# A change to a kernel

A Trainium2 kernel in raw Bass. Each change is traced through the code before it is run; then its result is given, and at the end why.

## The inputs

The reference program's inputs, by name, type and shape:

~~~text
L0_attn_x: float32 [4, 512, 128]
L0_attn_ln_g: float32 [128]
L0_attn_ln_b: float32 [128]
L0_attn_mh_g: float32 [8, 64]
L0_attn_mh_b: float32 [8, 64]
L0_attn_W_up_l: float32 [256, 128]
L0_attn_b_up_l: float32 [256]
L0_attn_W_up_r: float32 [512, 128]
L0_attn_b_up_r: float32 [512]
L0_attn_W_down: float32 [128, 512]
L0_attn_b_down: float32 [128]
L0_attn_conv_w: float32 [4]
L0_attn_conv_b: float32 []
L0_attn_W_skip: float32 [512, 256]
L0_attn_b_skip: float32 [512]
L0_attn_W_i: float32 [8, 256]
L0_attn_b_i: float32 [8]
L0_attn_W_f: float32 [8, 256]
L0_attn_b_f: float32 [8]
L0_attn_W_o: float32 [512, 256]
L0_attn_b_o: float32 [512]
L0_attn_W_q: float32 [512, 256]
L0_attn_b_q: float32 [512]
L0_attn_W_k: float32 [512, 256]
L0_attn_b_k: float32 [512]
L0_attn_W_v: float32 [512, 256]
L0_attn_b_v: float32 [512]
L0_ffn_w_router: float32 [128, 8]
L0_ffn_w1: float32 [8, 128, 512]
L0_ffn_b1: float32 [8, 512]
L0_ffn_w2: float32 [8, 512, 128]
L0_ffn_b2: float32 [8, 128]
~~~

## The kernel

This version passes the check below. Parts that the changes do not touch are left out, as marked.

~~~python
import math
from contextlib import ExitStack
import concourse.bass as bass
from concourse import mybir
F32 = mybir.dt.float32
F32R = mybir.dt.float32r
BF16 = mybir.dt.bfloat16
I32 = mybir.dt.int32
U32 = mybir.dt.uint32
ALU = mybir.AluOpType
ACT = mybir.ActivationFunctionType
AX_X = mybir.AxisListType.X
P = 128
D = 128
NT = 16
NB = 4
NC = 4
S = NC * P
NE = 8
F = 512
# ... lines 21 to 27 stand in the diff
HID = H * HD
NP_ = H // 2
CAP = 15.0
NEG = -1.0e30
CONST = {}
# ... lines 33 to 46 left out
class Steps:
    def __init__(self, eng, sem):
        self.eng, self.sem, self.base, self.n = eng, sem, 0, 0
    def did(self, ins):
        ins.then_inc(self.sem, 1)
        self.n += 1
    def do(self, ins):
        self.did(ins)
        self.eng.wait_ge(self.sem, self.base + self.n)
    def settle(self):
        self.eng.wait_ge(self.sem, self.base + self.n)
    def loop(self, i, per):
        self.before = self.base + self.n
        self.base, self.n, self.per = self.before + i * per, 0, per
    def looped(self, count):
        assert self.n == self.per, (self.n, self.per)
        self.base, self.n = self.before + count * self.per, 0
def macaron(nc, x, consts, colpack, rowpack, w_router, w1, w2, b2, wul, wult, wurt, wqt, wkt, wskt, wvt, wot,
# ... lines 65 to 72 stand in the diff
        def sem(name):
            return ctx.enter_context(nc.semaphore(name))
        bank = [ctx.enter_context(nc.psum_tensor(f"bank{i}", [P, 512], F32)) for i in range(8)]
        with ExitStack() as first:
            def whole(name, shape):
                return first.enter_context(nc.sbuf_tensor(name, shape, F32))
            W2 = whole("W2", [P, NE, FC, D])
            BROWS = whole("BROWS", [P, 4 * HID])
            WQT, WKT, WSKT = (whole(name, [P, 2, HID]) for name in ("WQT", "WKT", "WSKT"))
            whole("UNDER_WVL", [P, 2 * HID])
            WURT = whole("WURT", [P, HID])
            WCT = whole("WCT", [P, 256])
            whole("UNDER_XTL", [P, 512])
# ... lines 86 to 92 stand in the diff
        WQL, WKL, WSKL = (sb(name, [P, 2, HID], F32R) for name in ("WQL", "WKL", "WSKL"))
        WVL, WOL, WURL = (sb(name, [P, HID], F32R) for name in ("WVL", "WOL", "WURL"))
        WCL = sb("WCL", [P, 256], F32R)
        XTL, XCL = sb("XTL", [P, 512], F32R), sb("XCL", [P, 2, 512], F32R)
        X = sb("X", [P, NT, D])
# ... lines 98 to 100 left out
        W1 = sb("W1", [P, NE, W1C])
        B2 = sb("B2", [P, NE, D])
        WR, WRC = sb("WR", [P, NE]), sb("WRC", [P, NE])
        TZ = sb("TZ", [P, D])
        FOLD = sb("FOLD", [P, 2, D])
# ... lines 106 to 110 left out
        WDT = sb("WDT", [P, FC, D])
# ... lines 112 to 123 left out
            if name in BROW:
                return BROWS[:, BROW[name]:BROW[name] + w]
            return ROWS[:, ROW[name]:ROW[name] + w]
# ... lines 127 to 133 stand in the diff
        LNA = sb("LNA", [P, 8, NT])
        EX = sb("EX", [P, NT, NE])
        OH = sb("OH", [P, NT, NE])
        RT = sb("RT", [P, 8, NT])
        TOTE = sb("TOTE", [P, NE, NT])
        INCL = sb("INCL", [P, NE, NT])
        RK = sb("RK", [P, NT, NE])
        CMP = sb("CMP", [P, NE, NT])
        EB = sb("EB", [P, 8, NE])
        BE = sb("BE", [P, 24, NE])
        EIDF = sb("EIDF", [P, 24])
# ... lines 145 to 159 stand in the diff
        SA = sb("SA", [P, 4, 6])
        LA = sb("LA", [P, 12, 4])
        YH = XNT[:, 0:2, :]
# ... lines 163 to 189 left out
        xn_flat = XN0[:, :, :].rearrange("p t w -> p (t w)")
# ... lines 191 to 202 left out
        OUT = sb("OUT", [P, HID])
        B2R = OUT[:, :].rearrange("p (j d) -> p j d", j=RING)
        OUTT = sb("OUTT", [P, FC, P])
        CREDIT = sb("CREDIT", [1, 13])
# ... lines 207 to 213 stand in the diff
        fill_made, out_stored = sem("fill_made"), sem("out_stored")
        slots_filled = [sem(f"slots_filled_{f}") for f in range(2)]
        dve_step, pool_step = sem("dve_step"), sem("pool_step")
        def per_ffn(name):
            return [sem(f"{name}_{f}") for f in range(2)]
        def per_ffn_ring(name, n=RING):
            return [[sem(f"{name}_{f}_{i}") for i in range(n)] for f in range(2)]
        var_ready, rstd_ready, xn_ready = per_ffn("var_ready"), per_ffn("rstd_ready"), per_ffn("xn_ready")
        shift_ready = per_ffn("shift_ready")
        xt_full, xt_copied, logits_full = per_ffn("xt_full"), per_ffn("xt_copied"), per_ffn("logits_full")
        shifted, exp_ready, onehot_ready = per_ffn("shifted"), per_ffn("exp_ready"), per_ffn("onehot_ready")
        ranks_full, pos_ready, scattered = per_ffn("ranks_full"), per_ffn("pos_ready"), per_ffn("scattered")
        eid_ready, xb_loaded = per_ffn("eid_ready"), per_ffn_ring("xb_loaded")
        xbt_full, xbt_copied, w1_copied = per_ffn("xbt_full"), per_ffn("xbt_copied"), per_ffn("w1_copied")
# ... lines 228 to 234 stand in the diff
        w2_loaded, w_high, w_low = sem("w2_loaded"), sem("w_high"), sem("w_low")
        xt_high, xc_high, xc_low = sem("xt_high"), sem("xc_high"), sem("xc_low")
        a_var, a_rstd, z_ready, u_ready = sem("a_var"), sem("a_rstd"), sem("z_ready"), sem("u_ready")
        ubd_ready = sem("ubd_ready")
        pj_full, pj_free = sem("pj_full"), [sem(f"pj_free_{i}") for i in range(2)]
        tr_full, tr_free = sem("tr_full"), sem("tr_free")
        tanh_ready, xc_ready, rows_ready = sem("tanh_ready"), sem("xc_ready"), sem("rows_ready")
        rth_ready, m3_ready = sem("rth_ready"), sem("m3_ready")
        dm_full, dm_free, st_full, pt_ready = sem("dm_full"), sem("dm_free"), sem("st_full"), sem("pt_ready")
        hv_full, hv_read, cs_ready, qs_ready = sem("hv_full"), sem("hv_read"), sem("cs_ready"), sem("qs_ready")
        cen_ready, sq_ready, hvar_ready = sem("cen_ready"), sem("sq_ready"), sem("hvar_ready")
        hn_ready, outg_ready = sem("hn_ready"), sem("outg_ready")
        PJ = bank[0:2]
        TR, DM = bank[2], bank[3]
        SB = bank[4:6]
        NB_ = bank[6:8]
# ... lines 251 to 253 left out
        TR_USES = ["k0", "k1", "u0", "k2", "u1", "o0", "d0", "k3", "u2", "o1", "d1", "o2", "d2", "o3", "d3"]
# ... lines 255 to 269 left out
        def tr_read_at(b, use):
            return tr_free, tr_at(b, use) + 1
        def tr_full_at(b, use):
            return tr_full, tr_at(b, use)
        block = ctx.enter_context(nc.Block())
        def over_blocks(eng, turn):
            for j in range(RING):
                turn(j, j, 0)
            with eng.Fori(1, NBLK // RING) as n:
                for j in range(RING):
                    turn(RING * n + j, j, n)
            for j in range(NBLK % RING):
                turn(NBLK // RING * RING + j, j, NBLK // RING)
        GROUPS = [[(0, NT // 2), (NT // 2, NT)], [(0, NT - 4), (NT - 4, NT)]]
        TAIL = NBLK // RING * RING
        @block.sync
        def _(sp):
# ... lines 287 to 293 stand in the diff
            sp.dma_start(K[:, FIRST:], consts[:, FIRST:KEPT]).then_inc(consts_loaded, 16)
            sp.dma_start(W1[:, :, :], w1).then_inc(ffn_loaded, 16)
            sp.dma_start(W2[:, :, :, :], w2).then_inc(ffn_loaded, 16)
            sp.dma_start(B2[:, :, :], b2.partition_broadcast(P)).then_inc(ffn_loaded, 16)
            sp.dma_start(slots[1].rearrange("(k p) w -> p k w", p=P), FILL).then_inc(slots_filled[1], 16)
            for f in range(2):
# ... lines 300 to 307 stand in the diff
                    sp.wait_ge(xbt_full[f], k + 1)
                    sp.wait_ge(idx_copied[f], k + 1)
                    load_block(k + RING, j)
                sp.wait_ge(scattered[f], 16 * NT)
                for j in range(RING):
                    load_block(j, j)
                with sp.Fori(0, TAIL // RING - 1) as n:
                    for j in range(RING):
                        turn(RING * n + j, j, n)
                for k in range(TAIL - RING, NBLK):
                    turn(k, k % RING, k // RING)
                for j in range(RING):
# ... lines 320 to 331 stand in the diff
            g = nc.gpsimd
            step = Steps(pool, pool_step)
            step.did(g.memset(MHALF[:, :], -0.5))
            def count(at, pattern, base, per_partition):
                n = math.prod(num for _, num in pattern)
                return g.iota(IO[:, at:at + n], pattern, base=base, channel_multiplier=per_partition,
# ... lines 338 to 345 left out
            step.did(g.memset(FILL, 0.0))
            step.settle()
            def rstd(f, group):
                lo, hi = GROUPS[f][group]
                pool.wait_ge(var_ready[f], group + 1)
                g.tensor_tensor(LNA[:, 5, lo:hi], LNA[:, 4, lo:hi], MHALF[:, lo:hi], ALU.pow).then_inc(rstd_ready[f], 1)
            def token_numbers(f):
                step.do(g.tensor_copy(XN[f][:, :, D], const("token")))
            def ffn(f):
                if f == 0:
                    pool.wait_ge(first_loaded, 32)
                    g.tensor_copy(FILL[:, :, D], const("fill")).then_inc(fill_made, 1)
                    rstd(0, 0)
                rstd(f, 1)
                if f == 0:
                    g.memset(ZB[:, :, :], 1.0)
                    g.memset(VX[:, :, :, :], 1.0).then_inc(cleared, 1)
# ... lines 363 to 378 stand in the diff
                                ALU.pow).then_inc(a_rstd, 1)
            def add_bdown(b):
                pool.wait_ge(u_ready, b + 1)
                g.tensor_tensor(UB[:, :, :], UB[:, :, :],
                                row("bdown", D).unsqueeze(1).to_broadcast([P, 4, D]), ALU.add).then_inc(ubd_ready, 1)
# ... lines 384 to 409 left out
            with pool.Fori(0, NB - 1) as b:
                step.loop(b, 3 * NC)
                sequence(b, False)
            step.looped(NB - 1)
            sequence(NB - 1, True)
            ffn(1)
        @block.scalar
        def _(act):
# ... lines 418 to 425 left out
            def xn_channels(f, q):
                act.wait_ge(xt_full[f], q + 1)
                a.activation(XNT[:, q, :], bank[q % 2][:, :], ACT.Copy).then_inc(xt_copied[f], 1)
            def layer_norm(f, group):
                act.wait_ge(shift_ready[f], group + 1)
                for t in range(*GROUPS[f][group]):
                    a.activation(XN[f][:, t, 0:D], X[:, t, :], ACT.Identity, scale=LNA[:, 5, t:t + 1],
                                 bias=LNA[:, 6, t:t + 1]).then_inc(xn_ready[f], 1)
            def ffn(f):
                for q in range(3 * f, 4):
                    xn_channels(f, q)
                if f == 0:
# ... lines 438 to 444 stand in the diff
                    a.activation(MASKB[:, :], const("mask"), ACT.Copy)
                    act.wait_ge(picks_ready, 1)
                    a.activation(SELQ[:, :, :].rearrange("p c (h s) -> p (c h) s", h=H),
# ... lines 448 to 450 left out
                    a.activation(WCH[:, :], bank[5][:, 0:256], ACT.Copy).then_inc(w_high, 1)
                    act.wait_ge(fold_full, 4)
                    act.wait_ge(skip_bias_ready, 1)
                    for high, i in ((WURH, 6), (WVH, 7), (WOH, 4)):
                        a.activation(high[:, :], bank[i][:, :], ACT.Copy).then_inc(w_high, 1)
                def x_block(k, j):
                    act.wait_ge(xbt_full[f], k + 1)
                    a.activation(XBT[:, j % 2, :], bank[j % 2][:, 0:P], ACT.Copy).then_inc(xbt_copied[f], 1)
                def relu(k, j):
                    act.wait_ge(h_full[f], 2 * k + 1)
                    for c in range(2):
                        ins = a.activation(HT[:, j % 2, c, :], bank[2 + j % 2][:, c * P:(c + 1) * P], ACT.Relu,
                                           bias=W1R[:, j % 2, F + c:F + c + 1])
                    ins.then_inc(relu_act[f], 1)
                def turn(k, j, n):
                    if not (isinstance(k, int) and k + 2 >= NBLK):
                        x_block(k + 2, (j + 2) % RING)
                    if not (isinstance(k, int) and k + 1 >= NBLK):
                        relu(k + 1, (j + 1) % RING)
# ... lines 470 to 476 left out
            def head_silu(b):
                act.wait_ge(xc_ready, b + 1)
                for j in range(2):
                    act.wait_ge(*pj_full_at(b, f"x{j}"))
                    i = pj_bank(f"x{j}")
                    a.activation(YH[:, j, :], PJ[i][:, :], ACT.Identity, scale=0.5, bias=HBX[:, j:j + 1])\
# ... lines 483 to 489 left out
            def head_gates(b):
                act.wait_ge(*pj_full_at(b, "gates"))
                i = pj_bank("gates")
                a.activation(TIF[:, 1, :], PJ[i][:, P:2 * P], ACT.Tanh, scale=1.0 / CAP, bias=BIF[:, 1:2])
                a.activation(TIF[:, 0, :], PJ[i][:, 0:P], ACT.Tanh, scale=1.0 / CAP, bias=BIF[:, 0:1])\
                 .then_inc(pj_free[i], 1)
            def head_qk(b, m):
# ... lines 497 to 499 left out
                a.activation(QKT[:, m, :], PJ[i][:, :], ACT.Identity, bias=col("bq", m)).then_inc(pj_free[i], 1)
            def head_columns(b):
# ... lines 502 to 505 left out
                a.activation(EW[:, :, :], cols[:, 1, :, 0:H], ACT.Exp)
                a.activation(MINB[:, :, :], per_chunk[:, 1], ACT.Copy)
                a.activation(DEC[:, :, :], per_chunk[:, 0], ACT.Exp).then_inc(dm_free, 1)
                act.wait_ge(*dm_read_at(b, "columns"))
            def take(b, c, what):
# ... lines 511 to 515 left out
                elif what == "o":
                    a.activation(OT[:, c % 2, :], PJ[i][:, :], ACT.Tanh, scale=0.5).then_inc(pj_free[i], 1)
                elif what == "r":
                    a.activation(RTH[:, :], PJ[i][:, :], ACT.Tanh, scale=0.5).then_inc(rth_ready, 1)
                else:
                    a.activation(SK[c], PJ[i][:, :], ACT.Copy).then_inc(pj_free[i], 1)
            def decays(b, c, hf):
# ... lines 523 to 525 left out
                for m in range(4):
                    h = 2 * m + hf
                    ins = a.activation(DT[:, hf, m, :], DM[:, m * P:(m + 1) * P], ACT.Exp, bias=AC[:, c, h:h + 1])
                ins.then_inc(dm_free, 1)
            def state_decays(b, c):
# ... lines 531 to 533 left out
                for m in range(4):
                    ins = a.activation(E1[:, m, :], DM[:, m * P:(m + 1) * P], ACT.Exp, bias=MINB[:, c, m:m + 1])
# ... lines 536 to 539 left out
            def out_t(b, c):
                act.wait_ge(*tr_full_at(b, f"o{c}"))
                a.activation(OUTT[:, :, :].rearrange("p m t -> p (m t)"), TR[:, :], ACT.Copy, scale=0.5)\
# ... lines 543 to 591 left out
            def split_weights():
                act.wait_ge(y_full[0], NBLK)
                act.wait_ge(attn_consts, 1)
                act.wait_ge(attn_loaded, 64)
                for high, weights, scale in ((WQH, WQT, 1.0), (WKH, WKT, HD ** -0.5), (WSKH, WSKT, 1.0)):
                    a.activation(high[:, :, :], weights[:, :, :], ACT.Copy, scale=scale).then_inc(w_high, 1)
# ... lines 598 to 611 left out
            with act.Fori(0, NB - 1) as b:
                sequence(b, False)
            sequence(NB - 1, True)
            ffn(1)
        @block.tensor
        def _(pe):
# ... lines 618 to 624 left out
            def xn_channels(f, q):
                if f == 0:
                    pe.wait_ge(x_loaded[q], 16)
                else:
                    pe.wait_ge(*tr_read_at(NB - 1 if q == 3 else NB - 2, "d3"))
                if q >= 2:
                    pe.wait_ge(xt_copied[f], q - 1)
                elif f == 1:
                    pe.wait_ge(*pj_read_at(NB - 1, PJ_USES[NPJ - 2 + q]))
                for j in range(4):
                    ins = t_.transpose(bank[q % 2][:, j * P:(j + 1) * P], X[:, 4 * q + j, :], ident)
                ins.then_inc(xt_full[f], 1)
            def logits(f, q):
                pe.wait_ge(xt_copied[f], q + 1)
                if f == 1:
                    pe.wait_ge(*dm_read_at(NB - 1, DM_USES[-1]))
                else:
                    pe.wait_ge(router_ready, 1)
                for t in range(4 * q, 4 * q + 4):
                    ins = mm(bank[3][:, t * NE:(t + 1) * NE], XNT[:, q, t % 4 * P:(t % 4 + 1) * P], WRC[:, :])
                ins.then_inc(logits_full[f], 1)
            def ffn(f):
                if f == 0:
                    pe.wait_ge(first_loaded, 32)
                    mm(bank[3][:, 2 * P:2 * P + NE], const("ones"), WR[:, :]).then_inc(router_sum, 1)
                for q in range(3 * f, 4):
                    xn_channels(f, q)
                    if q > 3 * f:
                        logits(f, q - 1)
                logits(f, 3)
                pe.wait_ge(onehot_ready[f], 1)
                oh = OH[:, :, :].rearrange("p t e -> p (t e)")
                mm(bank[2][:, 0:P], const("tri"), oh)
                mm(bank[2][:, P:2 * P], const("ones"), oh).then_inc(ranks_full[f], 1)
                if f == 0:
# ... lines 660 to 662 left out
                    for j in range(2):
                        ins = mm(bank[4][:, j * D:(j + 1) * D], WULT[:, 3 + j * P:3 + (j + 1) * P], TZ[:, :])
                    ins.then_inc(fold_full, 1)
                    pe.wait_ge(folds_ready, 2)
                    mm(bank[5][:, 0:256], TZ[:, :], WCT[:, :])
                    mm(bank[6][:, :], TZ[:, :], WURT[:, :], True, False)
                    mm(bank[6][:, :], ident[0:1, :], row("br", HID)[0:1, :], False, True).then_inc(fold_full, 1)
                    pe.wait_ge(folds_ready, 3)
                    for i, w, bias in ((7, WVT, "bv"), (4, WOT, "bo")):
                        for j in range(2):
                            mm(bank[i][:, :], FOLD[:, j, :], w[:, j, :], j == 0, False)
                        mm(bank[i][:, :], ident[0:1, :], row(bias, HID)[0:1, :], False, True).then_inc(fold_full, 1)
                    pe.wait_ge(bif_scaled, 1)
                    for i in range(2):
                        ins = mm(bank[3 - i][:, 2 * P:2 * P + 1], HEADS[32 * i:32 * i + H, :], col("bif", 0, 32 * i, 32 * i + H))
# ... lines 678 to 684 left out
                def turn_x(k, j, n):
                    pe.wait_ge(xb_loaded[f][j], 16 * (n + 1))
                    t_.transpose(bank[j % 2][:, 0:P], XB[:, j, 0:D], ident).then_inc(xbt_full[f], 1)
                def up(k, j):
                    pe.wait_ge(xbt_copied[f], k + 1)
                    pe.wait_ge(w1_copied[f], k + 1)
                    for c in range(FC):
                        ins = mm(bank[2 + j % 2 + 2 * (c // 2)][:, (c % 2) * P:(c % 2 + 1) * P],
# ... lines 693 to 695 left out
                def down(k, j, e):
                    pe.wait_ge(relu_act[f], k + 1)
                    pe.wait_ge(relu_dve[f], k + 1)
                    if not (isinstance(k, int) and k < 2):
                        pe.wait_ge(y_ready[f], k - 1)
                    for c in range(FC):
                        ins = mm(bank[6 + j % 2][:, 0:D], HT[:, j % 2, c, :], W2[:, e, c, :], c == 0, c == FC - 1)
                    ins.then_inc(y_full[f], 1)
                def turn(k, j, n):
                    e = pe.value_load(EID[0:1, bass.ds(k, 1)], min_val=0, max_val=NE - 1)
                    if not (isinstance(k, int) and k + 2 >= NBLK):
                        turn_x(k + 2, (j + 2) % RING, n + (j + 2) // RING)
                    if not (isinstance(k, int) and k + 1 >= NBLK):
                        up(k + 1, (j + 1) % RING)
# ... lines 710 to 730 left out
            def head_x(b):
                pe.wait_ge(*pj_read_at(b, "z"))
                for j in range(2):
                    at = slice(j * P, (j + 1) * P)
                    mm3(pj_wait(b, f"x{j}")[:, :], (WCH[:, at], WCL[:, at]), (XTH[:, :], XTL[:, :]))\
# ... lines 736 to 749 left out
            def head_qk(b, high, low, name, between=None):
                if name == "q":
                    pe.wait_ge(xc_low, b + 1)
                for m in range(4):
# ... lines 754 to 756 left out
                    for j in range(2):
                        at = slice(m * P, (m + 1) * P)
                        ins = mm3(dst[:, :], (high[:, j, at], low[:, j, at]), (XCH[:, j, :], XCL[:, j, :]),
# ... lines 760 to 773 left out
            def project(b, c, what):
                at = slice(c * P, (c + 1) * P)
                if what == "s":
                    parts = [((XCH[:, j, at], XCL[:, j, at]), (WSKH[:, j, :], WSKL[:, j, :])) for j in range(2)]
                else:
                    high, low = {"v": (WVH, WVL), "o": (WOH, WOL), "r": (WURH, WURL)}[what]
                    parts = [((XTH[:, at], XTL[:, at]), (high[:, :], low[:, :]))]
# ... lines 781 to 809 left out
            def from_state(b, c):
# ... lines 811 to 813 left out
                else:
                    pe.wait_ge(*tr_read_at(b, f"u{c - 1}"))
# ... lines 816 to 821 left out
            def to_state(b, c):
                pe.wait_ge(*pj_read_at(b, f"v{c}"))
                pe.wait_ge(*tr_read_at(b, f"k{c}"))
# ... lines 825 to 843 left out
            def down_out(b, c):
                dst = tr_wait(b, f"d{c}")
                for m in range(4):
                    ins = mm(dst[:, 0:D], OUTT[:, m, :], WDT[:, m, :], m == 0, m == 3)
                ins.then_inc(tr_full, 1)
            def chunk(b, c, last):
# ... lines 850 to 886 left out
                if last and c == 3:
                    for q in range(3):
                        logits(1, q)
# ... lines 890 to 923 left out
            with pe.Fori(0, NB - 1) as b:
                sequence(b, False)
            sequence(NB - 1, True)
            ffn(1)
        @block.vector
        def _(dve):
# ... lines 930 to 932 left out
            def bc(ap, shape):
                return ap.unsqueeze(len(ap.shape)).to_broadcast(shape)
            def moments(st, w, n):
                did(v.tensor_tensor(w[:, 0, :], st[:, :, 1], st[:, :, 4], ALU.add))
                did(v.tensor_tensor(w[:, 1, :], st[:, :, 1], st[:, :, 4], ALU.subtract))
                do(v.tensor_tensor(w[:, 2, :], st[:, :, 2], st[:, :, 5], ALU.add))
                did(v.tensor_scalar(w[:, 0, :], w[:, 0, :], 0.5, None, ALU.mult))
                do(v.scalar_tensor_tensor(out=w[:, 1, :], in0=w[:, 1, :], scalar=0.25, in1=w[:, 1, :],
# ... lines 941 to 952 stand in the diff
                    if f == 0 and t % 4 == 0:
                        dve.wait_ge(x_loaded[t // 4], 16)
                    did(v.bn_stats(ST[:, t, :], X[:, t, :]))
                step.settle()
                moments(ST[:, lo:hi, :], LNA[:, :, lo:hi], D)
                v.tensor_scalar(LNA[:, 4, lo:hi], LNA[:, 3, lo:hi], 1e-5, None, ALU.add).then_inc(var_ready[f], 1)
            def router():
                dve.wait_ge(router_sum, 1)
                v.scalar_tensor_tensor(out=WRC[:, :], in0=bank[3][:, 2 * P:2 * P + NE], scalar=-1.0 / D, in1=WR[:, :],
                                       op0=ALU.mult, op1=ALU.add).then_inc(router_ready, 1)
            def shift(f, group):
                lo, hi = GROUPS[f][group]
                dve.wait_ge(rstd_ready[f], group + 1)
                v.scalar_tensor_tensor(out=LNA[:, 6, lo:hi], in0=LNA[:, 0, lo:hi], scalar=-1.0, in1=LNA[:, 5, lo:hi],
                                       op0=ALU.mult, op1=ALU.mult).then_inc(shift_ready[f], 1)
            def ffn(f):
# ... lines 969 to 971 left out
                    layer_moments(0, 0)
                layer_moments(f, 1)
                if f == 0:
# ... lines 975 to 988 stand in the diff
                                        TOTE[:, :, :].rearrange("p e t -> p (e t)"), 0.0, ALU.mult, ALU.add))
                do(v.tensor_tensor(CMP[:, :, :], bc(INCL[:, :, NT - 1], [P, NE, NT]),
                                   const("thr").unsqueeze(1).to_broadcast([P, NE, NT]), ALU.is_gt))
                did(v.tensor_tensor(INCL[:, :, :], INCL[:, :, :], TOTE[:, :, :], ALU.subtract))
                do(v.tensor_reduce(EB[:, 0, :], CMP[:, :, :], AX_X, ALU.add))
                do(v.tensor_tensor_scan(EB[:, 1, :], const("ones")[:, 0:NE], EB[:, 0, :], 0.0, ALU.mult, ALU.add))
                do(v.tensor_tensor(EB[:, 2, :], EB[:, 1, :], EB[:, 0, :], ALU.subtract))
                do(v.scalar_tensor_tensor(out=INCL[:, :, :], in0=bc(EB[:, 2, :], [P, NE, NT]), scalar=float(P),
                                          in1=INCL[:, :, :], op0=ALU.mult, op1=ALU.add))
                do(v.tensor_tensor(RK[:, :, :], bank[2][:, 0:P].rearrange("p (t e) -> p t e", e=NE),
                                   INCL[:, :, :].rearrange("p e t -> p t e"), ALU.add))
# ... lines 1000 to 1017 stand in the diff
                if f == 0:
                    attn_setup()
                dve.wait_ge(ffn_loaded, 48)
                def copy_idx(k, j):
# ... lines 1022 to 1027 stand in the diff
                    if not (isinstance(k, int) and k < 2):
                        dve.wait_ge(relu_act[f], k - 1)
                        dve.wait_ge(relu_dve[f], k - 1)
                    v.tensor_copy(B2R[:, j, :], B2[:, e, :])
                    v.tensor_copy(W1R[:, j % 2, :], W1[:, e, :]).then_inc(w1_copied[f], 1)
                def relu(k, j):
                    dve.wait_ge(h_full[f], 2 * k + 2)
                    for c in range(2):
                        ins = v.tensor_scalar(HT[:, j % 2, 2 + c, :], bank[4 + j % 2][:, c * P:(c + 1) * P],
                                              W1R[:, j % 2, F + 2 + c:F + 3 + c], 0.0, ALU.add, ALU.max)
# ... lines 1038 to 1044 stand in the diff
                    if within(1):
                        relu(k + 1, (j + 1) % RING)
                        copy_idx(k + 1, (j + 1) % RING)
                    if within(3):
                        copy_w1(k + 3, (j + 3) % RING)
                    add_b2(k, j)
                copy_w1(0, 0)
                copy_w1(1, 1)
                copy_idx(0, 0)
                relu(0, 0)
                copy_w1(2, 2)
# ... lines 1056 to 1069 stand in the diff
                dve.wait_ge(counted, 1)
                do(v.tensor_scalar(WHERE[:, 0:3], IO[:, 1:4], 0.0, None, ALU.is_ge))
                do(v.tensor_reduce(where(4), WHERE[:, 0:3], AX_X, ALU.add))
                do(v.scalar_tensor_tensor(out=where(5), in0=where(4), scalar=-float(Q), in1=IO[:, 0:1],
                                          op0=ALU.mult, op1=ALU.add))
                do(v.tensor_scalar(WHERE[:, 6:9], IO[:, 4:7], where(5), None, ALU.is_le))
                do(v.tensor_reduce(where(9), WHERE[:, 6:9], AX_X, ALU.add))
# ... lines 1077 to 1079 left out
                do(v.tensor_reduce(where(11), WHERE[:, 12:15], AX_X, ALU.add))
# ... lines 1081 to 1100 left out
                did(v.tensor_tensor(rowm, rowm, bc(CMASK[:, :], [P, NC, NP_]), ALU.mult))
                did(v.tensor_scalar(DECLQ[:, :].rearrange("p (o e) -> p o e", o=2),
                                    bc(IO[:, 16:18], [P, 2, HD]), where(15), None, ALU.is_equal))
                step.settle()
            def attn_setup():
# ... lines 1106 to 1118 left out
                do(v.tensor_copy(FOLD[:, :, :].rearrange("p j c -> p (j c)"), bank[4][:, 0:2 * D]))
# ... lines 1120 to 1124 left out
                do(v.tensor_reduce(HBX[:, :], BSH[:, :, :], AX_X, ALU.add))
# ... lines 1126 to 1137 left out
                do(v.tensor_tensor(SK23[0:1, 0, :], SK23[0:1, 0, :], SKIPB[0:1, :].bitcast(F32), ALU.subtract))
# ... lines 1139 to 1141 left out
                for i in range(2):
                    did(v.tensor_copy(BIF[:, i:i + 1], bank[3 - i][:, 2 * P:2 * P + 1]))
                dve.wait_ge(w_high, 1)
                did(v.tensor_tensor(WCL[:, :], bank[5][:, 0:256], WCH[:, :].bitcast(F32), ALU.subtract))
                for n, (low, high, i) in enumerate(((WURL, WURH, 6), (WVL, WVH, 7), (WOL, WOH, 4))):
                    dve.wait_ge(w_high, n + 2)
                    did(v.tensor_tensor(low[:, :], bank[i][:, :], high[:, :].bitcast(F32), ALU.subtract))
# ... lines 1149 to 1156 left out
            def norm_moments(b):
                for j in range(4):
                    did(v.bn_stats(SA[:, j, :], X[:, bass.ds(b * 4 + j, 1), :].rearrange("p a d -> p (a d)")))
                step.settle()
                moments(SA, LA, D)
                v.tensor_scalar(LA[:, 5, :], LA[:, 3, :], 1.0 + 1e-6, 1e-11, ALU.mult, ALU.add)
                v.tensor_scalar(LA[:, 4, :], LA[:, 3, :], 1e-5, None, ALU.add).then_inc(a_var, 1)
                xs = X[:, bass.ds(b * 4, 4), :]
                do(v.tensor_tensor(UB[:, :, :], xs, bc(LA[:, 0, :], [P, 4, D]), ALU.subtract))
            def scale_norm(b):
                dve.wait_ge(a_rstd, b + 1)
                v.tensor_tensor(ZB[:, :, 1:], UB[:, :, 1:], bc(LA[:, 7, :], [P, 4, D - 1]), ALU.mult).then_inc(z_ready, 1)
                dve.wait_ge(z_ready, b + 1)
                v.tensor_tensor(UB[:, :, :], UB[:, :, :], bc(LA[:, 6, :], [P, 4, D]), ALU.mult).then_inc(u_ready, 1)
            def add_u(b):
                xs = X[:, bass.ds(b * 4, 4), :]
                dve.wait_ge(ubd_ready, b + 1)
                do(v.tensor_tensor(xs, xs, UB[:, :, :], ALU.add))
            def low_weights():
                dve.wait_ge(w_high, 5)
                did(v.tensor_tensor(WQL[:, :, :], WQT[:, :, :], WQH[:, :, :].bitcast(F32), ALU.subtract))
                dve.wait_ge(w_high, 6)
                did(v.scalar_tensor_tensor(out=WKL[:, :, :], in0=WKT[:, :, :], scalar=HD ** -0.5,
                                           in1=WKH[:, :, :].bitcast(F32), op0=ALU.mult, op1=ALU.subtract))
                dve.wait_ge(w_high, 7)
                did(v.tensor_tensor(WSKL[:, :, :], WSKT[:, :, :], WSKH[:, :, :].bitcast(F32), ALU.subtract))
                step.settle()
                v.memset(CREDIT[:, 0:1], 0.0).then_inc(w_low, 1)
            def low_xt(b):
                dve.wait_ge(xt_high, b + 1)
                v.tensor_tensor(XTL[:, :], PJ[0][:, :], XTH[:, :].bitcast(F32), ALU.subtract).then_inc(pj_free[0], 1)
            def low_xc(b):
                dve.wait_ge(xc_high, b + 1)
                dve.wait_ge(*pj_full_at(b, "gates"))
                v.tensor_tensor(XCL[:, :, :], XC[:, :, :], XCH[:, :, :].bitcast(F32), ALU.subtract).then_inc(xc_low, 1)
# ... lines 1192 to 1198 left out
            def gate_scans(b):
# ... lines 1200 to 1202 left out
                do(v.scalar_tensor_tensor(out=AG[:, 0, :], in0=TIF[:, 0, :], scalar=CAP, in1=FL[:, 0, :],
                                          op0=ALU.mult, op1=ALU.subtract))
                do(v.tensor_tensor_scan(FL[:, 1, :], AG[:, 0, :], AG[:, 0, :], NEG, ALU.max, ALU.max))
                v.tensor_tensor(ENDS[:, :, :], bc(FL[:, :, P - 1], [P, 2, NC]),
                                CMASK[:, :].unsqueeze(1).to_broadcast([P, 2, NC]), ALU.mult).then_inc(carry_ready, 1)
            def gate_rows(b):
# ... lines 1209 to 1213 left out
                do(v.tensor_reduce(PAIR[:, 1:2], MINC[:, :], AX_X, ALU.add))
                do(v.tensor_scalar(MM[:, :], FL[:, 1, :], PAIR[:, 1:2], None, ALU.max))
                did(v.tensor_copy(MHI[:, :], MM[:, :]))
                did(v.tensor_scalar(AG[:, 1, :], AG[:, 0, :], MM[:, P - 1:P], None, ALU.subtract))
                did(v.tensor_tensor(PAIR[:, 0:1], PAIR[:, 1:2], MM[:, P - 1:P], ALU.subtract))
                step.settle()
                v.tensor_tensor(GM[:, :, :], bc(PAIR[:, :], [P, 2, NC * NP_]),
# ... lines 1221 to 1227 left out
            def take_k(b, c):
# ... lines 1229 to 1231 left out
                v.tensor_tensor(KW[:, c % 2, :, :], TR[:, :].rearrange("p (h d) -> p h d", h=H),
                                bc(EW[:, c, :], [P, H, HD]), ALU.mult).then_inc(tr_free, 1)
# ... lines 1234 to 1248 left out
            def new_state(b, c):
# ... lines 1250 to 1252 left out
                do(v.tensor_tensor(CS[:, :, :], CS[:, :, :], bc(DEC[:, c, :], [P, NP_, HD + 1]), ALU.mult))
                v.tensor_tensor(CS[:, :, :], CS[:, :, :], TR[:, 0:260].rearrange("p (m d) -> p m d", m=4),
                                ALU.add).then_inc(tr_free, 1)
                dve.wait_ge(*tr_read_at(b, f"u{c}"))
            def centre(b, c):
# ... lines 1258 to 1264 left out
                do(v.reciprocal(DN[:, 1, :, :], DN[:, 0, :, :]))
                did(v.tensor_tensor(h2[:, 0], sums[0][:, :, 0:HD], bc(DN[:, 1, 0, :], [P, NP_, HD]), ALU.mult))
                step.settle()
                v.tensor_tensor(h2[:, 1], sums[1][:, :, 0:HD], bc(DN[:, 1, 1, :], [P, NP_, HD]), ALU.mult)\
# ... lines 1269 to 1274 left out
                do(v.tensor_reduce(HS[:, 0, :], H2[:, :, :], AX_X, ALU.add))
                do(v.tensor_scalar(HS[:, 0, :], HS[:, 0, :], 1.0 / HD, None, ALU.mult))
                v.tensor_tensor(H2[:, :, :], H2[:, :, :], bc(HS[:, 0, :], [P, H, HD]), ALU.subtract)\
                 .then_inc(cen_ready, 1)
            def variance(b, c):
                dve.wait_ge(sq_ready, b * NC + c + 1)
                do(v.tensor_reduce(HS[:, 1, :], SQ[:, :, :], AX_X, ALU.add))
# ... lines 1282 to 1289 left out
            def update_x(b, c):
                dve.wait_ge(*tr_full_at(b, f"d{c}"))
                t = X[:, bass.ds(b * 4 + c, 1), :].rearrange("p a d -> p (a d)")
                v.tensor_tensor(t, t, TR[:, 0:D], ALU.add).then_inc(tr_free, 1)
            def chunk(b, c, last):
# ... lines 1295 to 1315 left out
                if last and c == 2:
                    shift(1, 0)
# ... lines 1318 to 1353 left out
            with dve.Fori(0, NB - 1) as b:
                step.loop(b, PER)
                sequence(b, False)
            step.looped(NB - 1)
            sequence(NB - 1, True)
            dve.wait_ge(*tr_read_at(NB - 1, "d3"))
            ffn(1)
def _shape_constants(np):
    k = np.zeros((P, NCONST), np.float32)
    def put(name, a):
        at, w = CONST[name]
        k[:a.shape[0], at:at + w] = a
# ... lines 1366 to 1370 left out
    for part in range(3):
        k[32 * part:32 * part + H, CONST["sel"][0]:CONST["sel"][0] + H * P] = -np.repeat(np.eye(H), P, axis=1)
    put("decl", (np.arange(H)[:, None] % 2) == (np.arange(P)[None, :] >= HD))
    put("decr", (np.arange(H)[:, None] // 2) == np.arange(NP_)[None, :])
    put("rev", np.tile(NE - np.arange(NE), (P, 1)))
    put("thr", np.tile(P * np.arange(NT), (P, 1)))
    put("fill", NT * P + P * np.arange(NBLK)[None, :] + p)
    put("token", P * np.arange(NT)[None, :] + p)
    put("blk", np.tile(np.arange(24), (P, 1)))
    put("reset", np.tile(np.arange(S) % P != 0, (P, 1)))
    put("reset16", np.tile(np.arange(NE * NT) % NT != 0, (P, 1)))
    return k
def kernel(**inputs):
# ... lines 1384 to 1404 left out
    w1 = np.concatenate([a["f_w1"].transpose(1, 0, 2), a["f_b1"].reshape(NE, FC, P).transpose(2, 0, 1)], axis=2)
    arrays = {
        "x": a["x"].reshape(NT * P, D), "consts": _shape_constants(np), "colpack": cols, "rowpack": rows,
        "w_router": a["f_w_router"], "w1": w1, "w2": a["f_w2"].reshape(NE, FC, P, D).transpose(2, 0, 1, 3),
        "b2": a["f_b2"], "wul": a["W_up_l"].reshape(2, P, D).transpose(1, 0, 2),
        "wult": np.concatenate([np.zeros((P, 3), np.float32), a["W_up_l"].T], axis=1), "wurt": a["W_up_r"].T,
# ... lines 1411 to 1415 left out
    for name, v in arrays.items():
        arrays[name] = v = np.ascontiguousarray(v)
        args.append(nc.dram_tensor(name, v.shape, _mybir.dt.from_np(v.dtype), kind="ExternalInput").ap())
    args.append(nc.dram_tensor("out", (NT * P, D), F32, kind="ExternalOutput").ap())
# ... lines 1420 to 1422 left out
~~~

## The check

Each version is built for the chip and then run in the instruction-level simulator with its race detector on. The run must end, and the outputs must be finite and agree with the reference within bounds. A version can fail by a data race, a semaphore race, a deadlock, NaN or inf, wrong values, a read of memory that it has not written, or a refusal by the build. The simulator fills memory that was never written with NaN and refuses most reads of bytes that still belong to an earlier tile.

## Change 1, to the kernel above

~~~diff
--- before.py
+++ after.py
@@ -21,7 +21,7 @@
 FC = F // P
 NBLK = NT + NE - 1
 W1C = F + FC
-SLOT = D + 1
+SLOT = [D + 1, D + 2]
 RING = 4
 H = 8
 HD = 64
@@ -65,8 +65,8 @@
             wift, wdt, out):
     x_v = x.rearrange("(t p) d -> p t d", p=P)
     out_v = out.rearrange("(t p) d -> p t d", p=P)
-    slots = [nc.dram_tensor(f"slots_{f}", [NBLK * P, SLOT], F32, kind="Internal").ap() for f in range(2)]
-    by_token = [nc.dram_tensor(f"by_token_{f}", [NT * P + NBLK * P, D], F32, kind="Internal").ap() for f in range(2)]
+    slots = [nc.dram_tensor(f"slots_{f}", [NBLK * P, SLOT[f]], F32, kind="Internal").ap() for f in range(2)]
+    by_token = nc.dram_tensor("by_token", [NT * P + NBLK * P, D], F32, kind="Internal").ap()
     with ExitStack() as ctx:
         def sb(name, shape, dt=F32):
             return ctx.enter_context(nc.sbuf_tensor(name, shape, dt))
@@ -86,7 +86,7 @@
             XC = whole("XC", [P, 2, 512])
         with ExitStack() as second:
             second.enter_context(nc.sbuf_tensor("BEFORE_XN1", [P, NE * FC * D + 4 * HID], F32))
-            XN1 = second.enter_context(nc.sbuf_tensor("XN1", [P, NT, SLOT], F32))
+            XN1 = second.enter_context(nc.sbuf_tensor("XN1", [P, NT, SLOT[1]], F32))
         WQH, WKH, WSKH = (sb(name, [P, 2, HID], F32R) for name in ("WQH", "WKH", "WSKH"))
         XCH = sb("XCH", [P, 2, 512], F32R)
         WVH, WOH, WURH, XTH = (sb(name, [P, HID], F32R) for name in ("WVH", "WOH", "WURH", "XTH"))
@@ -127,7 +127,7 @@
         def col(name, i=0, lo=0, hi=P):
             return COLS[lo:hi, COL[name] + i:COL[name] + i + 1]
         ident = const("ident")
-        XN0 = sb("XN0", [P, NT, SLOT])
+        XN0 = sb("XN0", [P, NT, SLOT[0]])
         XN = [XN0, XN1]
         XNT = sb("XNT", [P, 4, 512])
         ST = sb("ST", [P, NT, 6])
@@ -145,15 +145,15 @@
         EID = sb("EID", [P, 24], I32)
         POS = sb("POS", [P, NT], U32)
         MHALF = sb("MHALF", [P, NT])
-        XB = sb("XB", [P, RING, SLOT])
-        IDX = sb("IDX", [P, RING], U32)
+        XB = sb("XB", [P, RING, SLOT[1]])
+        IDX, WT = sb("IDX", [P, RING], U32), sb("WT", [P, RING])
         XBT = sb("XBT", [P, 2, P])
         W1R = sb("W1R", [P, 2, W1C])
         HT = sb("HT", [P, 2, FC, P])
         YB = sb("YB", [P, RING, D])
         QKT = sb("QKT", [P, 8, 512])
         QT, KT = QKT[:, 0:4, :], QKT[:, 4:8, :]
-        FILL = QKT[:, :, :].rearrange("p a n -> p (a n)")[:, 0:NBLK * SLOT].rearrange("p (k w) -> p k w", w=SLOT)
+        FILL = QKT[:, :, :].rearrange("p a n -> p (a n)")[:, 0:NBLK * SLOT[1]].rearrange("p (k w) -> p k w", w=SLOT[1])
         YG = QT.rearrange("p a (t d) -> p (a t) d", d=D)
         ZB = sb("ZB", [P, 4, D])
         UB = sb("UB", [P, 4, D])
@@ -207,7 +207,7 @@
         x_loaded = [sem(f"x_loaded_{q}") for q in range(4)]
         first_loaded, consts_loaded, cols_loaded = sem("first_loaded"), sem("consts_loaded"), sem("cols_loaded")
         ffn_loaded, folds_loaded, attn_loaded = sem("ffn_loaded"), sem("folds_loaded"), sem("attn_loaded")
-        router_sum, router_ready = sem("router_sum"), sem("router_ready")
+        router_sum, router_ready, weights_ready = sem("router_sum"), sem("router_ready"), sem("weights_ready")
         cleared, constants_cast = sem("cleared"), sem("constants_cast")
         counted, picks_ready = sem("counted"), sem("picks_ready")
         bif_scaled, bif_full, carry_ready = sem("bif_scaled"), sem("bif_full"), sem("carry_ready")
@@ -228,7 +228,8 @@
         idx_copied = per_ffn("idx_copied")
         h_full, relu_act, relu_dve = per_ffn("h_full"), per_ffn("relu_act"), per_ffn("relu_dve")
         y_full, y_ready, y_sent = per_ffn("y_full"), per_ffn("y_ready"), per_ffn_ring("y_sent")
-        y_loaded, ffn_done = per_ffn_ring("y_loaded"), per_ffn("ffn_done")
+        y_summed = sem("y_summed")
+        y_loaded, ffn_done = [sem(f"y_loaded_{q}") for q in range(4)], sem("ffn_done")
         folds_ready, fold_full, folds_split = sem("folds_ready"), sem("fold_full"), sem("folds_split")
         skip_bias_ready = sem("skip_bias_ready")
         attn_consts = sem("attn_consts")
@@ -287,7 +288,7 @@
             for q in range(4):
                 sp.dma_start(X[:, 4 * q:4 * q + 4, :], x_v[:, 4 * q:4 * q + 4, :]).then_inc(x_loaded[q], 16)
             sp.wait_ge(fill_made, 1)
-            sp.dma_start(slots[0].rearrange("(k p) w -> p k w", p=P), FILL).then_inc(slots_filled[0], 16)
+            sp.dma_start(slots[0].rearrange("(k p) w -> p k w", p=P), FILL[:, :, 0:SLOT[0]]).then_inc(slots_filled[0], 16)
             sp.dma_start(COLS[:, :], colpack).then_inc(cols_loaded, 16)
             sp.dma_start(BROWS[0:1, :], rowpack[0:NBROW].unsqueeze(0)).then_inc(cols_loaded, 16)
             sp.dma_start(ROWS[:, :], rowpack[NBROW:NBROW + NROW].partition_broadcast(P)).then_inc(cols_loaded, 16)
@@ -300,8 +301,11 @@
                 if f == 1:
                     sp.wait_ge(pj_full, NB * NPJ)
                     sp.dma_start(W2[:, :, :, :], w2).then_inc(w2_loaded, 16)
+                    for q in range(4):
+                        sp.wait_ge(*tr_read_at(NB - 1 if q == 3 else NB - 2, "d3"))
+                        sp.dma_start(out_v[:, 4 * q:4 * q + 4, :], X[:, 4 * q:4 * q + 4, :]).then_inc(out_stored, 16)
                 def load_block(k, j):
-                    sp.dma_start(XB[:, j, :], slots[f][bass.ds(k * P, P), :]).then_inc(xb_loaded[f][j], 16)
+                    sp.dma_start(XB[:, j, 0:SLOT[f]], slots[f][bass.ds(k * P, P), :]).then_inc(xb_loaded[f][j], 16)
                 def turn(k, j, n):
                     if isinstance(k, int) and k + RING >= NBLK:
                         return
@@ -320,12 +324,9 @@
                     sp.wait_ge(y_sent[f][j], 16 * len(range(j, NBLK, RING)))
                 if f == 0:
                     sp.wait_ge(slots_filled[1], 16)
-                for q in range(4):
-                    sp.dma_start(YG[:, 4 * q:4 * q + 4, :], by_token[f][512 * q:512 * (q + 1), :]
-                                 .rearrange("(t p) d -> p t d", p=P)).then_inc(y_loaded[f][q], 16)
-            for g in range(4):
-                sp.wait_ge(ffn_done[1], 4 * g + 4)
-                sp.dma_start(out_v[:, 4 * g:4 * g + 4, :], X[:, 4 * g:4 * g + 4, :]).then_inc(out_stored, 16)
+                    for q in range(4):
+                        sp.dma_start(YG[:, 4 * q:4 * q + 4, :], by_token[512 * q:512 * (q + 1), :]
+                                     .rearrange("(t p) d -> p t d", p=P)).then_inc(y_loaded[q], 16)
             sp.wait_ge(out_stored, 64)
         @block.gpsimd
         def _(pool):
@@ -363,16 +364,25 @@
                 token_numbers(f)
                 pool.wait_ge(slots_filled[f], 16)
                 pool.wait_ge(pos_ready[f], 1)
+                if f == 1:
+                    pool.wait_ge(weights_ready, 1)
                 pool.wait_ge(xn_ready[f], NT)
                 for t in range(NT):
                     g.indirect_dma_start(out=slots[f], out_offset=bass.IndirectOffsetOnAxis(ap=POS[:, t:t + 1], axis=0),
                                          in_=XN[f][:, t, :], in_offset=None).then_inc(scattered[f], 16)
+                if f == 1:
+                    pool.wait_ge(out_stored, 64)
                 for k in range(NBLK):
                     j = k % RING
                     pool.wait_ge(y_ready[f], k + 1)
-                    g.indirect_dma_start(out=by_token[f],
-                                         out_offset=bass.IndirectOffsetOnAxis(ap=IDX[:, j:j + 1], axis=0),
-                                         in_=YB[:, j, :], in_offset=None).then_inc(y_sent[f][j], 16)
+                    at = bass.IndirectOffsetOnAxis(ap=IDX[:, j:j + 1], axis=0)
+                    if f == 0:
+                        g.indirect_dma_start(out=by_token, out_offset=at, in_=YB[:, j, :], in_offset=None)\
+                            .then_inc(y_sent[f][j], 16)
+                    else:
+                        g.indirect_dma_start(out=out, out_offset=at, in_=YB[:, j, :], in_offset=None,
+                                             bounds_check=NT * P - 1, oob_is_err=False, compute_op=ALU.add)\
+                            .then_inc(y_sent[f][j], 16)
             def norms(b):
                 pool.wait_ge(a_var, b + 1)
                 g.tensor_tensor(LA[:, 6:8, :], LA[:, 4:6, :], MHALF[:, 0:8].rearrange("p (i j) -> p i j", i=2),
@@ -438,7 +448,12 @@
                     layer_norm(0, 0)
                 layer_norm(f, 1)
                 act.wait_ge(shifted[f], 1)
-                a.activation(EX[:, :, :], EX[:, :, :], ACT.Exp).then_inc(exp_ready[f], 1)
+                if f == 0:
+                    a.activation(EX[:, :, :], EX[:, :, :], ACT.Exp).then_inc(exp_ready[f], 1)
+                else:
+                    for t in range(NT):
+                        a.activation(EX[:, t, :], bank[3][:, t * NE:(t + 1) * NE], ACT.Exp, scale=LNA[:, 5, t:t + 1],
+                                     bias=LNA[:, 7, t:t + 1], accum_out=RT[:, 2, t:t + 1]).then_inc(exp_ready[f], 1)
                 if f == 0:
                     act.wait_ge(consts_loaded, 16)
                     a.activation(IDB[:, :], ident, ACT.Copy)
@@ -941,12 +956,12 @@
                                           op0=ALU.mult, op1=ALU.mult))
                 do(v.scalar_tensor_tensor(out=w[:, 3, :], in0=w[:, 2, :], scalar=1.0 / n, in1=w[:, 1, :],
                                           op0=ALU.mult, op1=ALU.add))
-            def combine(f, q):
-                dve.wait_ge(y_loaded[f][q], 16)
+            def combine(q):
+                dve.wait_ge(y_loaded[q], 16)
                 for t in range(4 * q, 4 * q + 4):
                     v.scalar_tensor_tensor(out=X[:, t, :], in0=YG[:, t, :], scalar=RT[:, 3, t:t + 1],
-                                           in1=X[:, t, :], op0=ALU.mult, op1=ALU.add).then_inc(ffn_done[f], 1)
-                dve.wait_ge(ffn_done[f], 4 * q + 4)
+                                           in1=X[:, t, :], op0=ALU.mult, op1=ALU.add).then_inc(ffn_done, 1)
+                dve.wait_ge(ffn_done, 4 * q + 4)
             def layer_moments(f, group):
                 lo, hi = GROUPS[f][group]
                 for t in range(lo, hi):
@@ -975,14 +990,20 @@
                     shift(0, 0)
                 dve.wait_ge(logits_full[f], 4)
                 logits = bank[3][:, 0:NT * NE].rearrange("p (t e) -> p t e", e=NE)
+                if f == 1:
+                    shift(f, 1)
                 do(v.tensor_reduce(RT[:, 0, :], logits, AX_X, ALU.max))
                 do(v.tensor_tensor(OH[:, :, :], logits, bc(RT[:, 0, :], [P, NT, NE]), ALU.is_equal))
+                if f == 1:
+                    v.scalar_tensor_tensor(out=LNA[:, 7, :], in0=RT[:, 0, :], scalar=-1.0, in1=LNA[:, 5, :],
+                                           op0=ALU.mult, op1=ALU.mult).then_inc(shifted[f], 1)
                 rev = const("rev").unsqueeze(1).to_broadcast([P, NT, NE])
                 do(v.tensor_tensor(OH[:, :, :], OH[:, :, :], rev, ALU.mult))
                 do(v.tensor_reduce(RT[:, 1, :], OH[:, :, :], AX_X, ALU.max))
                 v.tensor_tensor(OH[:, :, :], rev, bc(RT[:, 1, :], [P, NT, NE]), ALU.is_equal)\
                     .then_inc(onehot_ready[f], 1)
-                shift(f, 1)
+                if f == 0:
+                    shift(f, 1)
                 dve.wait_ge(ranks_full[f], 1)
                 do(v.tensor_copy(TOTE[:, :, :], bank[2][:, P:2 * P].rearrange("p (t e) -> p e t", e=NE)))
                 do(v.tensor_tensor_scan(INCL[:, :, :].rearrange("p e t -> p (e t)"), const("reset16"),
@@ -1000,18 +1021,24 @@
                 do(v.tensor_tensor(RK[:, :, :], RK[:, :, :], OH[:, :, :], ALU.mult))
                 do(v.tensor_reduce(RT[:, 4, :], RK[:, :, :], AX_X, ALU.add))
                 v.tensor_copy(POS[:, :], RT[:, 4, :]).then_inc(pos_ready[f], 1)
-                do(v.tensor_tensor(EX[:, :, :], logits, bc(RT[:, 0, :], [P, NT, NE]), ALU.subtract))
-                v.tensor_tensor(EX[:, :, :], EX[:, :, :], bc(LNA[:, 5, :], [P, NT, NE]), ALU.mult)\
-                    .then_inc(shifted[f], 1)
-                if f == 0:
+                if f == 0:
+                    do(v.tensor_tensor(EX[:, :, :], logits, bc(RT[:, 0, :], [P, NT, NE]), ALU.subtract))
+                    v.tensor_tensor(EX[:, :, :], EX[:, :, :], bc(LNA[:, 5, :], [P, NT, NE]), ALU.mult)\
+                        .then_inc(shifted[f], 1)
                     gate_masks()
-                dve.wait_ge(exp_ready[f], 1)
-                did(v.tensor_reduce(RT[:, 2, :], EX[:, :, :], AX_X, ALU.add))
+                    dve.wait_ge(exp_ready[f], 1)
+                    did(v.tensor_reduce(RT[:, 2, :], EX[:, :, :], AX_X, ALU.add))
+                else:
+                    dve.wait_ge(exp_ready[f], NT)
+                    do(v.reciprocal(RT[:, 3, :], RT[:, 2, :]))
+                    v.tensor_scalar(XN1[:, :, D + 1], RT[:, 3, :], 0.5, None, ALU.mult).then_inc(weights_ready, 1)
                 do(v.tensor_tensor(BE[:, :, :], bc(const("blk"), [P, 24, NE]),
                                    EB[:, 1, :].unsqueeze(1).to_broadcast([P, 24, NE]), ALU.is_ge))
-                did(v.reciprocal(RT[:, 3, :], RT[:, 2, :]))
+                if f == 0:
+                    did(v.reciprocal(RT[:, 3, :], RT[:, 2, :]))
                 do(v.tensor_reduce(EIDF[:, :], BE[:, :, :], AX_X, ALU.add))
-                did(v.tensor_scalar(RT[:, 3, :], RT[:, 3, :], 0.5, None, ALU.mult))
+                if f == 0:
+                    did(v.tensor_scalar(RT[:, 3, :], RT[:, 3, :], 0.5, None, ALU.mult))
                 do(v.tensor_scalar(EIDF[:, :], EIDF[:, :], float(NE - 1), None, ALU.min))
                 v.tensor_copy(EID[:, :], EIDF[:, :]).then_inc(eid_ready[f], 1)
                 dve.wait_ge(eid_ready[f], 1)
@@ -1022,6 +1049,8 @@
                     dve.wait_ge(xbt_full[f], k + 1)
                     if not (isinstance(k, int) and k < RING):
                         dve.wait_ge(y_sent[f][j], 4 * (k - j))
+                    if f == 1:
+                        v.tensor_copy(WT[:, j:j + 1], XB[:, j, D + 1:D + 2])
                     v.tensor_copy(IDX[:, j:j + 1], XB[:, j, D:D + 1]).then_inc(idx_copied[f], 1)
                 def copy_w1(k, j):
                     e = dve.value_load(EID[0:1, bass.ds(k, 1)], min_val=0, max_val=NE - 1)
@@ -1038,7 +1067,16 @@
                     ins.then_inc(relu_dve[f], 1)
                 def add_b2(k, j):
                     dve.wait_ge(y_full[f], k + 1)
-                    v.tensor_tensor(YB[:, j, :], bank[6 + j % 2][:, 0:D], B2R[:, j, :], ALU.add).then_inc(y_ready[f], 1)
+                    if f == 0:
+                        v.tensor_tensor(YB[:, j, :], bank[6 + j % 2][:, 0:D], B2R[:, j, :], ALU.add)\
+                            .then_inc(y_ready[f], 1)
+                    else:
+                        v.tensor_tensor(YB[:, j, :], bank[6 + j % 2][:, 0:D], B2R[:, j, :], ALU.add)\
+                            .then_inc(y_summed, 1)
+                        dve.wait_ge(y_summed, k + 1)
+                        dve.wait_ge(idx_copied[f], k + 1)
+                        v.tensor_scalar(YB[:, j, :], YB[:, j, :], WT[:, j:j + 1], None, ALU.mult)\
+                            .then_inc(y_ready[f], 1)
                 def turn(k, j, n):
                     def within(i):
                         return not (isinstance(k, int) and k + i >= NBLK)
@@ -1056,14 +1094,13 @@
                 over_blocks(dve, turn)
                 if f == 0:
                     low_weights()
-                combine(f, 0)
-                if f == 0:
+                    combine(0)
                     norm_moments(0)
                     scale_norm(0)
-                    combine(0, 1)
+                    combine(1)
                     low_xt(0)
-                for q in range(2 - f, 4):
-                    combine(f, q)
+                    for q in range(2, 4):
+                        combine(q)
             def gate_masks():
                 def where(i):
                     return WHERE[:, i:i + 1]
~~~

### Trace

1. Hunks, in order.
 - `SLOT` becomes `[129, 130]`. `slots[f]` takes its own width, and `by_token` becomes one DRAM tensor.
 - XN1 is [P,16,130]; XN0 stays at 129. XB is [P,4,130], WT [P,4] is new, and FILL is 23*130 wide over QKT.
 - Semaphores: `weights_ready` and `y_summed` are new; `y_loaded` has four, `ffn_done` one.
 - SP: `slots[0]` is filled from FILL columns 0:129. For f=1, X is stored to `out` before the blocks. The YG loads are only for f=0, and the final stores are gone.
 - Pool: waits on `weights_ready` and `out_stored`. For f=1 it scatters into `out` with ADD and a bounds check.
 - ACT: for f=1, sixteen Exp instructions from bank 3, with `accum_out` into RT[:,2,t].
 - DVE: `combine` only for f=0; `shift(1,1)` moves earlier; LNA[:,7] is new, as are the XN1 column 129, the WT copy and the scaling in `add_b2`.

2. FILL. 23*130 = 2990 floats, and QKT holds 4096. `g.memset(FILL, 0.0)` clears all 130 columns, and column 128 then gets `const("fill")`. Column 129 is therefore 0 in every filler row. The f=0 source `FILL[:, :, 0:SLOT[0]]` is [P,23,129], which matches `slots[0]`. The QKT reuse stays behind `sp.wait_ge(slots_filled[1], 16)`, which still precedes the YG loads.

3. XN1's place. It starts after W2 (4096 floats) and BROWS (2048), where WQT/WKT/WSKT and later WQL/WKL/WSKL lie, 1024 floats each. Its 2080 floats cover WQL, WKL and the first 32 of WSKL (16 before). Could a write hit WSKL while PE still reads it?
 - Group 0, t 0..11, ends below 12*130 = 1560, inside WKL.
 - Group 1 starts at 1560 and reaches WSKL from t=15 (offset 1950). It needs `shift_ready[1] >= 2`, from `shift(1, 1)` in `ffn(1)`, after `dve.wait_ge(*tr_read_at(NB - 1, "d3"))`.
 - d3 is PE's last output of the sequence, and the Trainium skill's TensorE page says matmuls complete in program order.
 - Pool's token column follows `rstd(1, 1)`, hence `var_ready[1] >= 2`, also after d3. The new column 129 is written by DVE after d3 too.
 No overlap in time.

4. Router for f=1. DVE waits `logits_full[1] >= 4`, then `shift(1,1)` waits `rstd_ready[1] >= 2`. Pool gives that after `layer_moments(1,1)`, which DVE issued earlier, so there is no cycle. RT[:,0] is made with `do`. LNA[:,7] = -max*rstd reads all 16 columns of LNA[:,5], both groups complete. ACT issues `layer_norm(1,1)`, waits `shifted[1]`, then computes exp(rstd*logit - rstd*max), the same value as the old subtract and multiply up to rounding. The scale and bias are [P,1] SBUF operands and the input is PSUM, legal for ACT.

5. Bank 3 during the Exps: does another engine touch it?
 - DVE's two reads of `logits` (max, is_equal) are both `do`, so they finish before `shifted` is raised.
 - DVE then reads bank 2 for TOTE and RK, and PE writes ranks to bank 2.
 - PE's first new write to bank 3 is `up(1,1)`, behind `w1_copied[1] >= 2`. `copy_w1(1, 1)` is issued after `dve.wait_ge(exp_ready[f], NT)`, with NT=16, and ACT increments exactly 16 times.
 The last Exp is complete before PE can write. No conflict.

6. `accum_out`. RT[:,2,t] still holds the f=0 sum. If the output were added to the old memory value, the weights would be wrong. The ScalarE table page describes an accumulator that sums along the free dimension, with an output of its own; nothing describes a read of the destination. Its reset between instructions is not stated by the Trainium skill. The normal reading gives each token's own sum. This stays a small risk. RT rows 1 and 4, written meanwhile by DVE, are disjoint bytes.

7. Weight column. `do(v.reciprocal(RT[:, 3, :], RT[:, 2, :]))` waits before `v.tensor_scalar(XN1[:, :, D + 1], ...)` reads it. Pool waits `weights_ready >= 1` before any f=1 scatter. Column 128 is settled by `token_numbers` and columns 0:128 by `xn_ready >= 16`. All 130 are written before the scatter. For f=0 the guarded reciprocal and multiply keep their old order.

8. SP stores. For q=0..2 the wait is d3 of b=2, for q=3 d3 of b=3; PE's `xn_channels(1, q)` reads X behind the same waits. Sequence 3 writes only X tiles 12..15, so tiles 0..11 are final. With `combine` gone for f=1, nothing writes X later. Does the q=3 wait block something attention needs? The next SP work is block loads, which need `scattered[1]`; d3 does not depend on them. W2 is issued first, as before. No cycle.

9. Order on `out`. Four stores add 16 each; `pool.wait_ge(out_stored, 64)` is the full sum, so all data has landed. The DMA page warns that an accumulate loses writes beside another access to the same bytes. The plain stores are excluded by this wait. Between accumulates, up to four blocks may be in flight, but every token has one one-hot expert and one slot, so its row is named once over all 23 blocks. Filler indices begin at 2048 and the bound is 2047 with `oob_is_err=False`, so they are skipped. The issuer is GpSimd, which the page requires for accumulation, and the data are fp32.

10. Block loop, f=1.
 - k=0: `copy_idx(0, 0)` waits `xbt_full >= 1`, copies WT[:,0], then IDX with the increment. VectorE is a strict FIFO, and the WT copy reads XB before the increment that lets SP reload the slot. `add_b2(0)` writes YB[:,0], waits `y_summed >= 1` and `idx_copied >= 1`, then scales in place and raises `y_ready`. The same-engine hazards have explicit waits.
 - k=6, j=2: `copy_idx(6)` waits y_sent[2] >= 4*(6-2) = 16, so block 2's scatter has landed and its scaling is long done. WT[:,2], IDX[:,2] and YB[:,2] are free. `copy_idx(7)` is issued before `add_b2(6)` but touches slot 3.
 - k=22, j=2: the wait is 80, five earlier uses of slot 2 (2, 6, 10, 14, 18), which matches. `y_summed` ends at 23.
 `idx_copied` may run one ahead, harmless because DVE alone raises it in order.

11. PE reuse of banks 6/7 waits `y_ready >= k-1`, now raised later, after the sum has read PSUM. The filler rows are finite values times 0.

12. End. SP still waits `y_sent[1][j]` for 16*6 (j=0..2) and 16*5 (j=3), which covers the accumulates into `out`. The f=0 DVE order is combine 0, norm, combine 1, low_xt, combine 2 and 3, as before. Removed `y_loaded[1]` and `ffn_done[1]` have no printed waiter left; omitted lines cannot be checked.

13. Weighing. Values agree: out = x + 0.5*p*(y+b2), and each row is added once. The riskiest access is the accumulating scatter into `out`, closed by `pool.wait_ge(out_stored, 64)`, unique token rows and the bound of 2047. What remains is `accum_out` and how the builder or detector treats the accumulating indirect DMA. The forecast is a pass.

Verdict before the run: it passes the check (chance of passing: 84 in 100).

### Result

The version passed the check.

## Why change 1 passed

A near version failed with a data race:

~~~text
PsumBankConflict: PSUM bank conflict (core 0): Activation READ(bank3) and the earlier DVE READ(bank3) both use PSUM bank 3, partitions 0-31, and nothing orders them: the earlier instruction is DVE instruction #785 and engine Activation is only synchronized with DVE instructions through #784.
Prior Instruction I-5230 : DVE TensorTensor out=[dt.float32@OH_set:[[128, 128], [1, 128]]] in=[dt.float32@bank3_set:[[512, 128], [1, 128]], dt.float32@RT_set:[[128, 128], [1, 16], [0, 8]]] op=AluOpType.is_equal  update:S[dve_step]++1
[cut]
~~~

From that version to this one:

~~~diff
--- before.py
+++ after.py
@@ -994,8 +994,8 @@
                     shift(f, 1)
                 do(v.tensor_reduce(RT[:, 0, :], logits, AX_X, ALU.max))
+                do(v.tensor_tensor(OH[:, :, :], logits, bc(RT[:, 0, :], [P, NT, NE]), ALU.is_equal))
                 if f == 1:
                     v.scalar_tensor_tensor(out=LNA[:, 7, :], in0=RT[:, 0, :], scalar=-1.0, in1=LNA[:, 5, :],
                                            op0=ALU.mult, op1=ALU.mult).then_inc(shifted[f], 1)
-                do(v.tensor_tensor(OH[:, :, :], logits, bc(RT[:, 0, :], [P, NT, NE]), ALU.is_equal))
                 rev = const("rev").unsqueeze(1).to_broadcast([P, NT, NE])
                 do(v.tensor_tensor(OH[:, :, :], OH[:, :, :], rev, ALU.mult))
@@ -1051,5 +1051,5 @@
                         dve.wait_ge(y_sent[f][j], 4 * (k - j))
                     if f == 1:
-                        did(v.tensor_copy(WT[:, j:j + 1], XB[:, j, D + 1:D + 2]))
+                        v.tensor_copy(WT[:, j:j + 1], XB[:, j, D + 1:D + 2])
                     v.tensor_copy(IDX[:, j:j + 1], XB[:, j, D:D + 1]).then_inc(idx_copied[f], 1)
                 def copy_w1(k, j):
@@ -1075,4 +1075,5 @@
                             .then_inc(y_summed, 1)
                         dve.wait_ge(y_summed, k + 1)
+                        dve.wait_ge(idx_copied[f], k + 1)
                         v.tensor_scalar(YB[:, j, :], YB[:, j, :], WT[:, j:j + 1], None, ALU.mult)\
                             .then_inc(y_ready[f], 1)
~~~

The tightest place is bank 3 at the f=1 router. ACT's new Exps read `bank[3]` as soon as `shifted[1]` rises, and DVE reads the same bank for the max and for the one-hot compare. This version issues `do(v.tensor_tensor(OH[:, :, :], logits, bc(RT[:, 0, :], [P, NT, NE]), ALU.is_equal))` before the instruction that raises `shifted[1]`. `do` waits for completion, so both DVE reads are over first.

The near version raised `shifted[1]` ahead of that compare. Its message names the pair: an Activation READ of bank3 and DVE #785, the `is_equal`, with ACT synchronized only through #784, likely the LNA[:, 7] instruction.

The rule comes from the message and the Trainium skill's PSUM page: two engines on one bank and quadrant collide, reads against reads included.

PE's next write to bank 3, `up(1, 1)`, waits `w1_copied[1]` at 2, which DVE gives only after `dve.wait_ge(exp_ready[f], NT)`, and ACT increments 16 times.

The near version also lacked `dve.wait_ge(idx_copied[f], k + 1)` before the multiply by `WT[:, j:j + 1]`, and counted the WT copy with `did` inside a loop. What these would do is not run.

On a chip. No chip run of this version is shown, and a pass in the simulator leaves that open.

The trace in hindsight. The forecast was right, and step 5 decided it: it notes that the max and `is_equal` reads "are both `do`, so they finish before `shifted` is raised", and bounds the later PE write by 16 increments. 

Recounted and holding: 2990 of 4096 floats, XN1's 2080 reaching 32 floats into WSKL, waits of 16 and 80 on slot 2, and 6, 6, 6 and 5 uses of the slots.

Step 6 rested on a normal reading of `accum_out`, and step 12 on left-out lines for the removed semaphores. The result settles, for the simulator only, that `accum_out` gives usable sums and that the accumulating indirect scatter into `out` is accepted.

To carry over. When work moves to another engine that reads PSUM directly, check that every earlier read of that bank by the old engine has completed before the semaphore that releases the new reader, since two reads also collide.
